# A change to a kernel

A Trainium2 kernel in raw Bass. Each change is traced through the code before it is run; then its result is given, and at the end why.

## The inputs

The reference program's inputs, by name, type and shape:

~~~text
L0_attn_x: float32 [2, 2048, 256]
L0_attn_query_proj: float32 [16, 16, 256]
L0_attn_key_proj: float32 [16, 16, 256]
L0_attn_value_proj: float32 [16, 64, 256]
L0_attn_output_proj: float32 [256, 16, 64]
L0_ffn_w_gate: float32 [704, 256]
L0_ffn_w_up: float32 [704, 256]
L0_ffn_w_down: float32 [256, 704]
L0_c: float32 [2, 256]
L0_wmod: float32 [256, 1536]
~~~

## The kernel

This version passes the check below. Parts that the changes do not touch are left out, as marked.

~~~python
import concourse.bass as bass
from concourse import mybir
from contextlib import ExitStack
F32 = mybir.dt.float32
F16 = mybir.dt.float16
BF16 = mybir.dt.bfloat16
I32 = mybir.dt.int32
F32R = mybir.dt.float32r
ALU = mybir.AluOpType
ACT = mybir.ActivationFunctionType
AX = mybir.AxisListType
B, N, D, H, VD, F = 2, 2048, 256, 16, 64, 704
HV = H * VD
P = 128
NT = N // P
EPS = 1e-5
BELOW_ONE = 1.0 - 2.0 ** -24
SNAP = 1.5 * 2.0 ** 22
EXPONENT = 0x7F800000
SQUARE = (2.0 ** 23 / 12.0) ** 0.5
FLOOR = 5461.0 * 1024.0
LEAST = 1e-30
GROUP = 4
NG = NT // GROUP
JT = H * NT
JG = JT // GROUP
UNITS = 2 * JT
LAG = 7
ERING = 8
EARLY = 9
FCH = 6
TILES = B * NT
QUADS = TILES // GROUP
V_AT, E_AT = 98272, 163808
WV_AT, WO_AT, OST_AT, VP_AT, WGU_AT, WQ_AT, WK_AT = 90080, 81888, 73696, 67552, 56288, 54240, 52192
HI_AT, ST_AT = 48096, 35808
class Tally:
    def __init__(self, sem, step=1):
        self.sem, self.step = sem, step
    def past(self, k):
        return self.sem, self.step * (k + 1)
class Own:
    def __init__(self, sem):
        self.sem, self.n = sem, 0
    def next(self):
        self.n += 1
        return self.sem, self.n
# ... lines 48 to 57 left out
        table, last = {}, [None] * 4
        for use, q in order:
# ... lines 60 to 64 left out
def adaln_block(nc, x, cT, wmod, wq, wk, wv, wo, wgu, wd, out):
    ctx = ExitStack()
    with ctx:
        def sb(name, shape, dt=F32):
            return ctx.enter_context(nc.sbuf_tensor(name, shape, dt))
        def place(name, shape, at, dt=F32):
            return nc.alloc_sbuf_tensor_at(name, shape, dt, offset=at)
        def tally(name, step=1):
            return Tally(ctx.enter_context(nc.semaphore(name)), step)
        def own(name):
            return Own(ctx.enter_context(nc.semaphore(name)))
        pe, act, dve, pool, sp = nc.tensor, nc.scalar, nc.vector, nc.gpsimd, nc.sync
        qk_d = nc.dram_tensor("qk_parts", [B, 2, 2, 256, N], F16).ap()
        o_d = nc.dram_tensor("o_heads", [B, 2, HV, N], F32).ap()
        rows_d = nc.dram_tensor("mod_rows", [4, B, D], F32).ap()
# ... lines 80 to 101 left out
        ost = place("ost", [P, 1024], OST_AT)
        ost_hi = place("ost_hi", [P, 1024], OST_AT + 4096, F32R)
        vp = place("vp", [P, 3, GROUP, 2, VD], VP_AT)
        nm = sb("nm", [P, 4, GROUP, 2])
        ssum = sb("ssum", [P, 4, GROUP, 2])
        dlt = sb("dlt", [P, 4, GROUP, 2])
        cor = sb("cor", [P, 4, GROUP, 2])
# ... lines 109 to 126 left out
        slot = [ctx.enter_context(nc.psum_tensor(f"slot{i}", [P, 1024], F32)) for i in range(3)]
        acc = ctx.enter_context(nc.psum_tensor("acc", [P, 1024], F32))
        quarter = [slot[2][:, 0:512], slot[2][:, 512:1024], acc[:, 0:512], acc[:, 512:1024]]
        def region(tensor, at, *shape):
            size = 1
            for s in shape:
                size *= s
            v = tensor[:, at:at + size]
            if len(shape) == 2:
                return v.rearrange("p (a b) -> p a b", b=shape[1])
            if len(shape) == 3:
                return v.rearrange("p (a b c) -> p a b c", b=shape[1], c=shape[2])
            return v
        def blocks(ap):
            return ap.rearrange("p (a b) -> p a b", b=16)
        def wide(ap, nb):
            return ap.unsqueeze(2).to_broadcast([P, nb, 16])
# ... lines 144 to 160 left out
        xn_r = region(e_sb, 0, NG, GROUP, D)
        part_r = [e_sb[:, at:at + 2048].bitcast(F16).rearrange("p (r a n) -> p r a n", r=4, a=2) for at in (8192, 10240)]
        wsq = [region(e_sb, 12288, 2, 256), region(e_sb, 12800, 2, 256)]
        x_t = x.rearrange("(b t p) d -> b p t d", p=P, t=NT)
        out_t = out.rearrange("(t p) d -> t p d", p=P)
        wm_d = wmod.rearrange("(k p) n -> p k n", p=P)
        v_v = v_sb[:, :].rearrange("p (t n) -> p t n", n=HV)
        e_v = e_sb[:, :].rearrange("p (r n) -> p r n", n=N)
        o_r = place("o_r", [P, 2, 2, 8, 256], V_AT, F32R)
        upper = place("upper", [P, 8, HV], V_AT + 8192 * 4, F32R)
# ... lines 171 to 192 left out
        tp = slot[2]
        proj = [slot[i][:, 0:D] for i in range(3)] + [acc[:, 0:D]] * (TILES - 3)
        def down_at(i):
            return acc[:, 512:512 + D] if i + 1 < TILES else acc[:, 0:D]
        def mix_range(i):
            return 0 if 0 <= i - 3 < TILES else F, F + D if 0 <= i - 1 < TILES else F
        got_c, got_mod, got_mod2 = tally("got_c", 16), tally("got_mod", 16), tally("got_mod2", 16)
        got_qkw, got_wv, got_wo = tally("got_qkw", 32), tally("got_wv", 16), tally("got_wo", 16)
# ... lines 201 to 203 left out
        stack_in = [tally(f"stack_in{s}", 128) for s in range(2)]
        o_out = tally("o_out", 64)
        o_in = [tally(f"o_in{s}", 32) for s in range(2)]
        x_in = [tally(f"x_in{s}", 16) for s in range(2)]
        out_out = [tally(f"out_out{s}", 16) for s in range(3)]
        made_ident, made_half, rstd_made, wv_low = tally("made_ident"), tally("made_half"), tally("rstd_made"), tally("wv_low")
        diff_made, vp_made = tally("diff_made"), tally("vp_made")
        wsq_made, root_made = tally("wsq_made"), tally("root_made")
        wo_split, wd_folded, spread = tally("wo_split"), tally("wd_folded"), tally("spread")
        head_split = tally("head_split")
        input_made, in_scaled, hid_scaled = tally("input_made"), tally("in_scaled"), tally("hid_scaled")
        pool_own = own("pool_own")
        c_exp, wqk_high, wv_high, tok_out = tally("c_exp"), tally("wqk_high"), tally("wv_high"), tally("tok_out")
        part_high, v_act, gu_turned = tally("part_high"), tally("v_act"), tally("gu_turned")
        dn_turned, exped, cor_made, took_high = tally("dn_turned"), tally("exped"), tally("cor_made"), tally("took_high")
        wgu_high, wdb_high, xq_high, hq_high = tally("wgu_high"), tally("wdb_high"), tally("xq_high"), tally("hq_high")
        silu_made, mix_squared, zx_made = tally("silu_made"), tally("mix_squared"), tally("zx_made")
        c_silu, mod_cols, xn_made, var_made = tally("c_silu"), tally("mod_cols"), tally("xn_made"), tally("var_made")
        part_low, wqk_low, tok_low, v_dve = tally("part_low"), tally("wqk_low"), tally("tok_low"), tally("v_dve")
        most_made, ratio_made, even_made = tally("most_made"), tally("ratio_made"), tally("even_made")
        lines_made = tally("lines_made")
        rows_read, rows_made, gu_quant, dn_quant = tally("rows_read"), tally("rows_made"), tally("gu_quant"), tally("dn_quant")
        maxed, took_low = tally("maxed"), tally("took_low")
        wgu_low, wdb_low, x2_made, moments = tally("wgu_low"), tally("wdb_low"), tally("x2_made"), tally("moments")
        var2_made, hid_mul, out_made = tally("var2_made"), tally("hid_mul"), tally("out_made")
        mix_normal, mix_added, mix_snapped = tally("mix_normal"), tally("mix_added"), tally("mix_snapped")
        xq_low, hq_low = tally("xq_low"), tally("hq_low")
        dve_own = own("dve_own")
        mod_mm, rows_mm, tok_turned, qk_mm = tally("mod_mm"), tally("rows_mm"), tally("tok_turned"), tally("qk_mm")
        v_mm, gu_turn, dn_turn, scored = tally("v_mm"), tally("gu_turn"), tally("dn_turn"), tally("scored")
        half_attended = tally("half_attended")
        attended, bound_mm, proj_mm, x_turned = tally("attended"), tally("bound_mm"), tally("proj_mm"), tally("x_turned")
        gate_mm, up_mm, h_turned, down_mm = tally("gate_mm"), tally("up_mm"), tally("h_turned"), tally("down_mm")
        rstd2_made = tally("rstd2_made")
        uses, last_uses = bank_uses()
        def values_copied(b, i, c):
            if i < EARLY:
                return v_act.past(b * (NT + EARLY) + 2 * i + c)
            return v_dve.past(b * (NT - EARLY) + i - EARLY) if c else v_act.past(b * (NT + EARLY) + EARLY + i)
        def quarter_read(use):
            kind, n = use
            if kind == "qk":
                return part_low.past(n)
            if kind == "v":
                tile, c = divmod(n, 2)
                return values_copied(*divmod(tile, NT), c)
            if kind == "rows":
                return rows_read.past(n)
            if kind == "gu":
                return gu_turned.past(n)
            return dn_turned.past((0, 2, 3, 5)[n])
        def quarter_of(b, kind, n):
            return quarter[uses[b][kind, n][0]]
        def normalised(b, g):
            return xn_made.past(b * NG + g)
        def load_x(b, g):
            sp.dma_start(x_v[:, g * GROUP:(g + 1) * GROUP, :],
                         x_t[b][:, g * GROUP:(g + 1) * GROUP, :]).then_inc(got_x[g].sem, 16)
        def load_qk_weights():
            sp.dma_start(wq_s[:, :, :], wq.rearrange("(k p) n -> p k n", p=P)).then_inc(got_qkw.sem, 16)
            sp.dma_start(wk_s[:, :, :], wk.rearrange("(k p) n -> p k n", p=P)).then_inc(got_qkw.sem, 16)
        def load_stack(b, h):
            s = h % 2
            if h >= 2:
                sp.wait_ge(*scored.past(b * UNITS + 2 * ((h - 2) * NT + NT - 1) + 1))
            rows = slice(h * 16, h * 16 + 16)
            q, k = qk_d[b, 0, :, rows, :], qk_d[b, 1, :, rows, :]
            odd = q.rearrange("a r (f c n) -> c a r f n", c=2, n=512)
            for c in range(2):
                for t in range(2):
                    at = c * 64 + t * 32
                    sp.dma_start(stq[at:at + 32, s, :].rearrange("p (f n) -> p f n", n=512),
                                 odd[c]).then_inc(stack_in[s].sem, 16)
                    sp.dma_start(stk[at:at + 32, s, :], k[t:t + 1].to_broadcast([2, 16, N])).then_inc(stack_in[s].sem, 16)
        def store_head(b, h):
            sp.wait_ge(*head_split.past(4 * (b * H + h) + 3))
            for part, src in enumerate((ost_hi[:, :].bitcast(F32), ost[:, :])):
                for half in range(2):
                    sp.dma_start(o_d[b, part, h * VD:(h + 1) * VD, half * 1024:(half + 1) * 1024],
                                 src[half * VD:(half + 1) * VD, :]).then_inc(o_out.sem, 16)
        def load_heads(u):
            b, r = divmod(u, NT // 2)
            if u >= 2:
                sp.wait_ge(*proj_mm.past(2 * u - 3))
            sp.wait_ge(*o_out.past(b * H + H - 1))
            for part in range(2):
                sp.dma_start(o_r[:, u % 2, part].bitcast(F32),
                             o_d[b, part, :, r * 256:(r + 1) * 256].rearrange("(c p) n -> p c n", p=P)).then_inc(o_in[u % 2].sem, 16)
        def load_tokens(q):
            b, r = divmod(q, NG)
            if q >= 2:
                sp.wait_ge(*x2_made.past(GROUP * q - GROUP - 1))
            sp.dma_start(xi_r[q % 2], x_t[b][:, r * GROUP:(r + 1) * GROUP, :]).then_inc(x_in[q % 2].sem, 16)
        def sync_program():
# ... lines 298 to 305 left out
            for b in range(B):
                if b:
                    sp.wait_ge(*attended.past(b * JT - 1))
                    for i in range(2):
                        sp.dma_start(wd_r[i], wd[i * P:(i + 1) * P, :]).then_inc(got_wd.sem, 16)
# ... lines 311 to 325 left out
                if b == 0:
                    sp.wait_ge(*rows_made.past(0))
                    for t, v in enumerate(row_order):
                        sp.dma_start(rows_d[v], mrow[32 * t:32 * t + B, :]).then_inc(rows_out.sem, 16)
                for j in range(JT + LAG):
                    if j == NT and b == 0:
                        sp.wait_ge(*rows_out.past(0))
                        for v, t in enumerate((ga, sbr, cb1, gb)):
                            sp.dma_start(t[:, :, :], rows_d[v:v + 1].to_broadcast([P, B, D])).then_inc(got_rows.sem, 16)
                    if j == ERING and b == B - 1:
                        sp.wait_ge(*v_mm.past(2 * B * NT - 1))
                        sp.dma_start(wo_s[:, :, :], wo.rearrange("(k p) n -> p k n", p=P)).then_inc(got_wo.sem, 16)
                    if j == JT - 8 and b + 1 < B:
                        sp.wait_ge(*vp_made.past(b * JG + JG - 4))
                        for g in range(NG):
                            load_x(b + 1, g)
                    if j in (JT - 8, JT - 4) and b == B - 1:
                        q = (j - JT + 8) // 4
                        sp.wait_ge(*vp_made.past(b * JG + JG - 4 + q))
                        load_heads(q)
                    if j == JT and b == B - 1:
                        sp.wait_ge(*vp_made.past(b * JG + JG - 2))
                        for q in range(2):
                            load_tokens(q)
# ... lines 350 to 366 left out
        def products(o, pairs):
            for n, (xl, xh, wl, wh) in enumerate(pairs):
                for m, (a, w) in enumerate(((xh, wh), (xh, wl), (xl, wh))):
                    mm = pe.matmul(o, a, w, start=(n == 0 and m == 0), stop=(n == len(pairs) - 1 and m == 2))
            return mm
        def idle_turns(o, n):
            for _ in range(n):
                pe.transpose(o[:, 0:P], ident[:, :], ident[:, :])
        def turn_tokens(b, g):
            z = slot[g % 2]
            pe.wait_ge(*normalised(b, g))
            if g >= 2:
                pe.wait_ge(*tok_out.past(b * NG + g - 2))
            elif b:
                pe.wait_ge(*exped.past(b * UNITS - 1))
            elif g == 1:
                pe.wait_ge(*ratio_made.past(0))
            if b == 0 and g == 0:
                pe.wait_ge(*made_ident.past(1))
            for k in range(2):
                for i in range(GROUP):
                    mm = pe.transpose(z[:, k * 512 + i * P:k * 512 + (i + 1) * P],
                                      xn_r[:, g, i, k * P:(k + 1) * P], ident[:, :])
            mm.then_inc(tok_turned.sem)
        def take_quarter(b, kind, n):
            q, before = uses[b][kind, n]
            if before:
                pe.wait_ge(*quarter_read(before))
            elif b == 0 and q < 2:
                pe.wait_ge(*mod_cols.past(0))
            elif b and q < 2:
                pe.wait_ge(*exped.past(b * UNITS - 1))
            elif b:
                pe.wait_ge(*(took_low if q == 2 else took_high).past(b * H - 1))
            return quarter[q]
        def bounds():
            pe.wait_ge(*wsq_made.past(0))
            pe.wait_ge(*most_made.past(0))
            for o in range(2):
                for r in range(2):
                    at = 4 * o + 2 * r
                    for k in range(2):
                        mm = pe.matmul(slot[1][:, at:at + 2], wsq[o][:, k, r * P:(r + 1) * P], most[:, 0, k, :],
                                       start=(k == 0), stop=(k == 1))
            mm.then_inc(bound_mm.sem)
        def queries_keys(b, g, r):
            w_lo, w_hi = (wq_lo, wq_hi) if r < 2 else (wk_lo, wk_hi)
            rows = r % 2
            o = take_quarter(b, "qk", (b * NG + g) * 4 + r)
            products(o, [(w_lo[:, k, rows * P:(rows + 1) * P], w_hi[:, k, rows * P:(rows + 1) * P],
                          hT_lo[g][:, k, :], hT_hi[g][:, k, :]) for k in range(2)]).then_inc(qk_mm.sem)
        def values(b, i, c):
            g, m = divmod(i, GROUP)
            o = take_quarter(b, "v", 2 * (b * NT + i) + c)
            products(o, [(hT_lo[g][:, k, m * P:(m + 1) * P], hT_hi[g][:, k, m * P:(m + 1) * P],
                          wv_lo[:, k, c * 512:(c + 1) * 512], wv_hi[:, k, c * 512:(c + 1) * 512])
                         for k in range(2)]).then_inc(v_mm.sem)
        def mod_rows_pe():
            pe.wait_ge(*got_mod2.past(0))
            pe.wait_ge(*lines_made.past(0))
            o = take_quarter(0, "rows", 0)
            for k in range(2):
                for t, v in enumerate(row_order):
                    mm = pe.matmul(o[32 * t:32 * t + 32, 0:D], lines[:, k].rearrange("p a b -> p (a b)"),
                                   wm[:, k, 512 + v * D:512 + (v + 1) * D], start=(k == 0), stop=(k == 1))
            mm.then_inc(rows_mm.sem)
        def turn_gate_up():
            pe.wait_ge(*gu_quant.past(1))
            for n in range(6):
                k, lo = n // 3, n % 3 * 4
                o = take_quarter(0, "gu", n)
                for j in range(min(4, 11 - lo)):
                    mm = pe.transpose(o[:, j * P:(j + 1) * P], wgu_r[:, lo + j, k * P:(k + 1) * P], ident[:, :])
                mm.then_inc(gu_turn.sem)
        def turn_down():
            pe.wait_ge(*dn_quant.past(1))
            for n in range(4):
                dt, lo, m = n // 2, (0, 4)[n % 2], (4, 2)[n % 2]
                o = take_quarter(1, "dn", n)
                for j in range(m):
                    w = min(P, F - (lo + j) * P)
                    mm = pe.transpose(o[0:w, j * P:(j + 1) * P],
                                      wd_r[dt][:, (lo + j) * P:(lo + j) * P + w], ident[:, :])
                mm.then_inc(dn_turn.sem)
        def prepare_pe(b):
            if b == 0:
                turn_tokens(0, 0)
                bounds()
                idle_turns(acc, 14)
            for g in range(NG):
                pe.wait_ge(*tok_low.past(b * NG + g))
# ... lines 458 to 472 left out
            if b:
                turn_down()
            else:
                turn_gate_up()
        def scores(b, j, half):
            h, i = divmod(j, NT)
            u = 2 * j + half
            s = u % 3
            if half == 0 and i == 0:
                pe.wait_ge(*stack_in[h % 2].past(b * (H // 2) + h // 2))
            if u >= 3:
                pe.wait_ge(*exped.past(b * UNITS + u - 3))
            elif s < 2:
                pe.wait_ge(*tok_out.past(b * NG + 2 + s))
            else:
                for q in range(2):
                    pe.wait_ge(*quarter_read(last_uses[b][q]))
            for c in range(2):
                for side in range(2):
                    mm = pe.matmul(slot[s][side * VD:(side + 1) * VD, c * 512:(c + 1) * 512],
                                   stk[c * 64:c * 64 + 64, h % 2, i * P + side * VD:i * P + (side + 1) * VD],
                                   stq[c * 64:c * 64 + 64, h % 2, half * 512:half * 512 + 512], start=True, stop=True)
            mm.then_inc(scored.sem)
        def attend(b, n):
            pair, step = divmod(n, 4)
            j = 2 * pair + step % 2
            last = step >= 2
            h, i = divmod(j, NT)
            g, gi = divmod(j, GROUP)
            if step == 0 and gi == 0:
                pe.wait_ge(*vp_made.past(b * JG + g))
            if step == 0 and i == 0 and h:
                pe.wait_ge(*took_low.past(b * H + h - 1))
                pe.wait_ge(*took_high.past(b * H + h - 1))
            elif step == 0 and i == 0:
                for q in range(2, 4):
                    pe.wait_ge(*quarter_read(last_uses[b][q]))
            if step == 2:
                pe.wait_ge(*half_attended.past(b * JT // 2 + pair))
            for side in range(2):
                c = (pair + last + side) % 2
                rows = slice(side * 64, side * 64 + 64)
                for half in range(2):
                    n0 = half * 1024 + c * 512
                    mm = pe.matmul(acc[half * VD:(half + 1) * VD, c * 512:(c + 1) * 512], vp[rows, g % 3, gi, half, :],
                                   e_v[rows, j % ERING, n0:n0 + 512], start=(i == 0 and not last),
                                   stop=(i == NT - 1 and last))
            if step == 1:
                mm.then_inc(half_attended.sem)
            if last:
                mm.then_inc(attended.sem)
        def project(i):
            u, r = divmod(i, 2)
            b = i // NT
            if r == 0:
                pe.wait_ge(*o_in[u % 2].past(u // 2))
            if i % NT == 0:
                pe.wait_ge(*wo_split.past(8 * b + 7))
            if i < 3:
                pe.wait_ge(*exped.past(B * UNITS - 1))
            elif i == 3:
                pe.wait_ge(*took_low.past(B * H - 1))
            else:
                pe.wait_ge(*x2_made.past(i - 1))
            products(proj[i], [(o_r[:, u % 2, 1, c, r * P:(r + 1) * P], o_r[:, u % 2, 0, c, r * P:(r + 1) * P],
                                wo_lo[b][:, c, :], wo_hi[b][:, c, :]) for c in range(8)]).then_inc(proj_mm.sem)
        def turn_x(i):
            pe.wait_ge(*in_scaled.past(i))
            if i:
                pe.wait_ge(*xq_low.past(i - 1))
            else:
                pe.wait_ge(*took_high.past(B * H - 1))
            for k in range(2):
                mm = pe.transpose(acc[:, 768 + k * P:768 + (k + 1) * P],
                                  mix_q[:, (i + 1) % 2, F + k * P:F + (k + 1) * P], ident[:, :])
            mm.then_inc(x_turned.sem)
        def down(i):
            b = i // NT
            pe.wait_ge(*hq_low.past(i))
            if i % NT == 0:
                pe.wait_ge(*wdb_low.past(b))
            if i == TILES - 1:
                pe.wait_ge(*x2_made.past(TILES - 1))
            elif i:
                pe.wait_ge(*out_made.past(i - 1))
            products(down_at(i), [(hqT_lo[:, i % 2, c, :], hqT_hi[i % 2][:, c // 2, c % 2 * P:(c % 2 + 1) * P], wdb_lo[b][:, c, :],
                                            wdb_hi[b][:, c, :]) for c in range(FCH)]).then_inc(down_mm.sem)
        def turn_h(i):
            pe.wait_ge(*hid_scaled.past(i))
            if i:
                pe.wait_ge(*hq_low.past(i - 1))
            else:
                pe.wait_ge(*x2_made.past(2))
            for c in range(FCH):
                mm = pe.transpose(tp[:, c * P:(c + 1) * P], mix_q[:, (i + 3) % 2, c * P:(c + 1) * P], ident[:, :])
            mm.then_inc(h_turned.sem)
        def gate_up(i):
            pe.wait_ge(*xq_low.past(i))
            if i:
                pe.wait_ge(*hid_mul.past(i - 1))
                pe.wait_ge(*silu_made.past(i - 1))
            else:
                pe.wait_ge(*wgu_low.past(1))
                pe.wait_ge(*x2_made.past(1))
            for w in range(2):
                for c in range(2):
                    n0 = w * F + c * 352
                    mm = products(gu[w][:, c * 512:c * 512 + 352],
                                  [(xqT_lo[:, i % 2, k, :], xqT_hi[:, i % 2, k, :], wgu_lo[:, k, n0:n0 + 352],
                                    wgu_hi[k][:, n0:n0 + 352]) for k in range(2)])
                mm.then_inc((up_mm if w else gate_mm).sem)
        def tensor_program():
            pe.wait_ge(*made_ident.past(1))
            idle_turns(acc, 26)
            pe.wait_ge(*got_mod.past(0))
            pe.wait_ge(*c_silu.past(0))
            for j in range(4):
                for k in range(2):
                    mm = pe.matmul(slot[2][:, 2 * j:2 * j + 2], wm[:, k, j * P:(j + 1) * P], sc4[:, 1, k, :],
                                   start=(k == 0), stop=(k == 1))
            mm.then_inc(mod_mm.sem)
            idle_turns(acc, 6)
            for b in range(B):
                prepare_pe(b)
                for j in range(JT + LAG):
                    if j == JT + 3 and b == B - 1:
                        project(0)
                        project(1)
                    jv = j - LAG
                    begins = jv > 0 and jv % NT == 0
                    for half in range(2):
                        if j < JT:
                            scores(b, j, half)
                        if jv >= 0 and not begins:
                            attend(b, 2 * jv + half)
                    if begins:
                        attend(b, 2 * jv)
                        attend(b, 2 * jv + 1)
                    if j < NT - EARLY:
                        for c in range(2):
                            values(b, EARLY + j, c)
                    if b + 1 < B and j in (JT + 3, JT + 5):
                        turn_tokens(b + 1, (j - JT) // 2 - 1)
            project(2)
            for i in range(2, TILES + 4):
                if i <= TILES + 1:
                    turn_x(i - 2)
                if 4 <= i <= TILES + 2:
                    turn_h(i - 4)
                if i == TILES + 2:
                    pe.wait_ge(*hid_mul.past(TILES - 1))
                    idle_turns(slot[0], 30)
                    turn_h(TILES - 1)
                if i + 1 < TILES:
                    project(i + 1)
                if i <= TILES + 1:
                    gate_up(i - 2)
                if i >= 4:
                    down(i - 4)
        def high(dst, src):
            return act.copy(dst, src)
        def take_tokens(b, g):
            z = slot[g % 2]
            act.wait_ge(*tok_turned.past(b * NG + g))
            if b == 0 and g == 0:
                act.wait_ge(*mod_cols.past(0))
            if b and g < 2:
                act.wait_ge(*attended.past(b * JT - 6 + g))
            for dst in (hT[g], hT_hi[g]):
                for k in range(2):
                    ins = act.activation(dst[:, k, :], z[:, k * 512:(k + 1) * 512], ACT.Identity,
                                         bias=sa[:, k, b:b + 1], scale=a1[:, k, b:b + 1])
            ins.then_inc(tok_out.sem)
        def part_act(b, g, r):
            n = (b * NG + g) * 4 + r
            act.wait_ge(*qk_mm.past(n))
            if g >= 2 or b:
                act.wait_ge(*part_out[g % 2][r].past((b * NG + g) // 2 - 1))
            if n == 0:
                act.wait_ge(*even_made.past(0))
            act.activation(part_r[g % 2][:, r, 0, :], quarter_of(b, "qk", n), ACT.Copy,
                           scale=even[:, r // 2, r % 2, b:b + 1]).then_inc(part_high.sem)
        def take_values_act(b, i):
            if i == 0:
                act.wait_ge(*normalised(b, NG - 1))
            if b == 0 and i == 4:
                act.wait_ge(*rows_mm.past(0))
            if b == 0 and i == 10:
                act.wait_ge(*rows_made.past(0))
            if b == 0 and i == 12:
                act.wait_ge(*rows_out.past(0))
            for c in range(2 if i < EARLY else 1):
                n = 2 * (b * NT + i) + c
                act.wait_ge(*v_mm.past(n))
                act.copy(v_sb[:, i * HV + c * 512:i * HV + (c + 1) * 512], quarter_of(b, "v", n)).then_inc(v_act.sem)
        def prepare_act(b):
            if b == 0:
# ... lines 670 to 674 left out
                take_tokens(0, 0)
            else:
                act.wait_ge(*attended.past(b * JT - 1))
            for g in range(NG):
                for r in range(4):
# ... lines 680 to 689 left out
            if b == 0:
                for n in range(6):
                    k, lo = n // 3, n % 3 * 4
                    m = min(4, 11 - lo)
                    act.wait_ge(*gu_turn.past(n))
                    act.copy(wguT[:, k, lo * P:(lo + m) * P], quarter_of(b, "gu", n)[:, 0:m * P]).then_inc(gu_turned.sem)
            else:
                for n in range(4):
                    dt, lo = n // 2, (0, 4)[n % 2]
                    o = quarter_of(b, "dn", n)
                    act.wait_ge(*dn_turn.past(n))
                    for j, r, c in ((0, P, 4),) if lo == 0 else ((0, P, 1), (1, VD, 1)):
                        act.copy(wdT[0:r, lo + j:lo + j + c, dt * P:(dt + 1) * P],
                                 o[0:r, j * P:(j + c) * P].rearrange("p (a b) -> p a b", b=P)).then_inc(dn_turned.sem)
        def exponent(b, j, half):
            g, i = divmod(j, GROUP)
            u = 2 * j + half
            act.wait_ge(*maxed.past(b * UNITS + u))
            if half == 0 and j >= ERING:
                act.wait_ge(*attended.past(b * JT + j - ERING))
            act.activation(e_v[:, j % ERING, half * 1024:(half + 1) * 1024], slot[u % 3][:, :], ACT.Exp,
                           bias=nm[:, g % 4, i, half:half + 1], accum_out=ssum[:, g % 4, i, half:half + 1]).then_inc(exped.sem)
        def attend_act(b):
            act.wait_ge(*v_mm.past(2 * (b * NT + EARLY) - 1))
            for p in range(2):
                for r in range(4):
                    act.wait_ge(*part_out[p][r].past(b * NG // 2 + 1))
            for j in range(JT + LAG):
                jv = j - LAG
                if j == ERING - 2:
                    act.wait_ge(*v_mm.past(2 * (b * NT + 3 * GROUP) - 1))
                if j == ERING - 1:
                    act.wait_ge(*v_mm.past(2 * (b * NT + NT) - 1))
                if b + 1 < B and j in (JT + 4, JT + 6):
                    take_tokens(b + 1, (j - JT) // 2 - 2)
                for half in range(2):
                    if half == 1 and jv >= 0 and jv % NT == NT - 1:
                        h = jv // NT
                        act.wait_ge(*attended.past(b * JT + jv))
                        if b * H + h >= 1:
                            act.wait_ge(*o_out.past(b * H + h - 1))
                        act.copy(ost[:, 512:1024], acc[:, 512:1024]).then_inc(took_high.sem)
                    if j < JT:
                        exponent(b, j, half)
                    if half == 0 and j < NT - EARLY:
                        take_values_act(b, EARLY + j)
                    if half == 0 and j % GROUP == 0 and GROUP <= j <= JT:
                        g = j // GROUP - 1
                        act.wait_ge(*diff_made.past(b * JG + g))
                        act.activation(cor[:, g % 4], dlt[:, g % 4], ACT.Exp).then_inc(cor_made.sem)
                if j == JT + 2 and b == B - 1:
                    act.wait_ge(*vp_made.past(B * JG - 1))
                    for k in range(2):
                        high(wgu_hi[k][:, :], wguT[:, k, :]).then_inc(wgu_high.sem)
                    stretch(0)
                    square(1)
                    stretch(1)
        def split_down_act(b):
            act.wait_ge(*wd_folded.past(b * FCH + FCH - 1))
            high(wdb_hi[b][:, :, :], wdb[b][:, :, :]).then_inc(wdb_high.sem)
        def square(i):
            lo, hi = mix_range(i)
            act.wait_ge(*mix_normal.past(i - 1))
            act.activation(mix_sq[:, lo:hi], mix_n[:, lo:hi], ACT.Square, scale=SQUARE).then_inc(mix_squared.sem)
        def stretch(i):
            act.wait_ge(*rstd2_made.past(i))
            if i:
                act.wait_ge(*input_made.past(i - 1))
            act.activation(zx, x2_r[:, i % 7, :], ACT.Identity, bias=shift[:, i % 2:i % 2 + 1],
                           scale=rstd[:, i % 2, 0:1]).then_inc(zx_made.sem)
        def take_x(i):
            act.wait_ge(*x_turned.past(i))
            if i >= 2:
                act.wait_ge(*up_mm.past(i - 2))
            high(xqT_hi[:, i % 2].rearrange("p a b -> p (a b)"), acc[:, 768:1024]).then_inc(xq_high.sem)
        def take_h(i):
            act.wait_ge(*h_turned.past(i))
            if i >= 2:
                act.wait_ge(*down_mm.past(i - 2))
            high(hqT_hi[i % 2], tp[:, 0:768].rearrange("p (a b) -> p a b", b=D)).then_inc(hq_high.sem)
        def silu(i):
            act.wait_ge(*gate_mm.past(i))
            if i >= 2:
                act.wait_ge(*hid_mul.past(i - 2))
            act.activation(sg[:, i % 2, :].rearrange("p (a b) -> p a b", b=352),
                           gu[0][:, :].rearrange("p (a b) -> p a b", b=512)[:, :, 0:352], ACT.Silu).then_inc(silu_made.sem)
        def scalar_program():
            act.dma_start(sc4[:, 0], cT).then_inc(got_c.sem, 16)
            act.dma_start(wm[:, :, 0:512], wm_d[:, :, 0:512]).then_inc(got_mod.sem, 16)
            act.wait_ge(*got_c.past(0))
            act.activation(sc4[:, 1], sc4[:, 0], ACT.Exp, scale=-1.0).then_inc(c_exp.sem)
            for b in range(B):
                prepare_act(b)
                attend_act(b)
            act.wait_ge(*attended.past(B * JT - 1))
            for i in range(2, TILES + 4):
                if i <= TILES + 1:
# ... lines 787 to 799 left out
        def low(eng, dst, full, hi):
            return eng.tensor_tensor(dst, full, hi.bitcast(F32), ALU.subtract)
        def settle(ins):
            sem, n = dve_own.next()
            ins.then_inc(sem)
            dve.wait_ge(sem, n)
        def stats(b, g):
            dve.wait_ge(*got_x[g].past(b))
            for i in range(GROUP):
                ins = dve.bn_stats(st6[:, g, i, :], x_v[:, g * GROUP + i, :])
            settle(ins)
            for i in range(GROUP):
                ins = dve.bn_aggr(mv[:, g, i, :], st6[:, g, i, :])
            settle(ins)
            dve.tensor_scalar(ve[:, g, :], mv[:, g, :, 1], EPS, None, ALU.add).then_inc(var_made.sem)
        def normalise(b, g):
            dve.wait_ge(*rstd_made.past(b * NG + g))
            if b:
                dve.wait_ge(*attended.past(b * JT - 8 + g // 2))
            for i in range(GROUP):
                ins = dve.tensor_scalar(xn_r[:, g, i, :], x_v[:, g * GROUP + i, :], mv[:, g, i, 0:1],
                                        rstd[:, g, i:i + 1], ALU.subtract, ALU.mult)
            ins.then_inc(xn_made.sem)
        def low_tokens(b, g):
            dve.wait_ge(*tok_out.past(b * NG + g))
            low(dve, hT_lo[g][:, :, :], hT[g], hT_hi[g][:, :, :]).then_inc(tok_low.sem)
        def weight_step(b, n):
# ... lines 827 to 833 left out
            if n == 0 and b == 1:
                dve.wait_ge(*got_wd.past(0))
                dve.wait_ge(*o_out.past(H - 1))
            if s == 0:
                ins = dve.tensor_reduce(amax, blocks(src), AX.X, ALU.max, apply_absolute_value=True)
# ... lines 839 to 852 left out
            else:
                dve.tensor_tensor(blocks(src), blocks(xn), wide(scale, nb), ALU.mult).then_inc((dn_quant if b else gu_quant).sem)
                return
            settle(ins)
        def mod_rows_dve():
            o = quarter_of(0, "rows", 0)
            dve.wait_ge(*rows_mm.past(0))
            dve.tensor_copy(mrow[64:96, :], o[64:96, 0:D])
            dve.tensor_scalar(mrow[96:128, :], o[96:128, 0:D], 1.0, None, ALU.add)
            sign, size, gate, src = tmp[0:64, 0, :], tmp[0:64, 1, :], mrow[0:64, :], o[0:64, 0:D]
            settle(dve.tensor_scalar(sign, src, 0.0, 2.0, ALU.is_ge, ALU.mult))
            dve.scalar_tensor_tensor(size, sign, -1.0, src, ALU.add, ALU.mult).then_inc(rows_read.sem)
            dve.wait_ge(*rows_read.past(0))
            settle(dve.tensor_scalar(size, size, 0.25, None, ALU.max))
            dve.scalar_tensor_tensor(gate, sign, -1.0, size, ALU.add, ALU.mult).then_inc(rows_made.sem)
        def level():
            dve.wait_ge(*bound_mm.past(0))
            settle(dve.tensor_scalar(bound[:, :, :, :], slot[1][:, 0:8].rearrange("p (o r b) -> p o r b", r=2, b=B),
                                     LEAST, None, ALU.max))
            settle(dve.reciprocal(even[:, 1], bound[:, 1]))
            dve.tensor_tensor(bound[:, 0], bound[:, 0], even[:, 1], ALU.mult).then_inc(ratio_made.sem)
            dve.wait_ge(*root_made.past(0))
            settle(dve.tensor_scalar(bound[:, 0].bitcast(I32), bound[:, 1].bitcast(I32), EXPONENT, None, ALU.bitwise_and))
            dve.reciprocal(even[:, 1], bound[:, 0])
            dve.tensor_scalar(even[:, 0], bound[:, 0], 0.25, None, ALU.mult).then_inc(even_made.sem)
            dve.wait_ge(*even_made.past(0))
        def part_dve(b, g, r):
            n = (b * NG + g) * 4 + r
            dve.wait_ge(*part_high.past(n))
            dve.scalar_tensor_tensor(part_r[g % 2][:, r, 1, :], quarter_of(b, "qk", n), even[:, r // 2, r % 2, b:b + 1],
                                     part_r[g % 2][:, r, 0, :], ALU.mult, ALU.subtract).then_inc(part_low.sem)
        def take_values_dve(b, i):
            tile = b * NT + i
            dve.wait_ge(*v_mm.past(2 * tile + 1))
            if b == 0 and i == 12:
                dve.wait_ge(*rows_out.past(0))
            if b == 0 and i == 13:
                dve.wait_ge(*gu_turn.past(5))
            if b and i == 10:
                dve.wait_ge(*dn_turn.past(3))
            dve.tensor_copy(v_sb[:, i * HV + 512:(i + 1) * HV], quarter_of(b, "v", 2 * tile + 1)).then_inc(v_dve.sem)
        def prepare_dve(b):
            if b == 0:
# ... lines 896 to 903 left out
                stats(0, 2)
            step = 0
            for g in range(NG):
                for r in range(4):
# ... lines 908 to 910 left out
                        low_tokens(0, 1)
                        stats(0, 3)
                    if b == 0 and g == 0 and r == 3:
                        normalise(0, 3)
                    if b == 0 and g == NG - 1:
                        weight_step(b, step)
                        step += 1
                if g + 2 < NG:
                    low_tokens(b, g + 2)
            for s in range(step, 18):
                if b == 0 and s == 13:
                    mod_rows_dve()
                weight_step(b, s)
        def maximum(b, j, half):
            g, i = divmod(j, GROUP)
            u = 2 * j + half
            dve.wait_ge(*scored.past(b * UNITS + u))
            dve.tensor_reduce(nm[:, g % 4, i, half:half + 1], slot[u % 3][:, :], AX.X, ALU.max, negate=True).then_inc(maxed.sem)
        def attend_dve(b):
            for j in range(JT + LAG):
                jv = j - LAG
                for half in range(2):
                    if j < JT:
                        maximum(b, j, half)
                if jv >= 0 and jv % NT == NT - 1:
                    h = jv // NT
                    dve.wait_ge(*attended.past(b * JT + jv))
                    if b * H + h >= 1:
                        dve.wait_ge(*o_out.past(b * H + h - 1))
                    dve.tensor_copy(ost[:, 0:512], acc[:, 0:512]).then_inc(took_low.sem)
                if j < NT - EARLY:
                    take_values_dve(b, EARLY + j)
                if j == JT + 2 and b + 1 < B:
                    stats(b + 1, 0)
                    stats(b + 1, 1)
                    normalise(b + 1, 0)
                    normalise(b + 1, 1)
                    stats(b + 1, 2)
                    low_tokens(b + 1, 0)
                    stats(b + 1, 3)
                    normalise(b + 1, 2)
                if j == JT + 6 and b + 1 < B:
                    low_tokens(b + 1, 1)
                    normalise(b + 1, 3)
                if j == JT + 2 and b == B - 1:
                    dve.wait_ge(*wgu_high.past(1))
                    dve.wait_ge(*attended.past(B * JT - 5))
                    dve.wait_ge(*got_rows.past(0))
                    for i in range(2):
                        token_moments(i)
                        low(dve, wgu_lo[:, i, :], wguT[:, i, :], wgu_hi[i][:, :]).then_inc(wgu_low.sem)
                    mix_normalise(1)
                    mix_snap(1)
        def token_moments(i):
            q, r = divmod(i, GROUP)
            x2 = x2_r[:, i % 7, :]
            dve.wait_ge(*proj_mm.past(i))
# ... lines 968 to 976 left out
        def hidden_product(i):
            dve.wait_ge(*up_mm.past(i))
            dve.wait_ge(*silu_made.past(i))
            dve.tensor_tensor(mix[:, 0:F].rearrange("p (a b) -> p a b", b=352),
                              sg[:, i % 2, :].rearrange("p (a b) -> p a b", b=352),
                              gu[1][:, :].rearrange("p (a b) -> p a b", b=512)[:, :, 0:352], ALU.mult).then_inc(hid_mul.sem)
# ... lines 983 to 999 left out
        def mix_snap(i):
            lo, hi = mix_range(i)
            dve.wait_ge(*mix_squared.past(i - 1))
            dve.scalar_tensor_tensor(mix_n[:, lo:hi], mix_sq[:, lo:hi], FLOOR, mix_n[:, lo:hi],
                                     ALU.add, ALU.add).then_inc(mix_added.sem)
            dve.wait_ge(*mix_added.past(i - 1))
            dve.scalar_tensor_tensor(mix_n[:, lo:hi], mix_sq[:, lo:hi], FLOOR, mix_n[:, lo:hi],
                                     ALU.add, ALU.subtract, reverse1=True).then_inc(mix_snapped.sem)
        def low_x(i):
            dve.wait_ge(*xq_high.past(i))
            low(dve, xqT_lo[:, i % 2].rearrange("p a b -> p (a b)"), acc[:, 768:1024],
                xqT_hi[:, i % 2].rearrange("p a b -> p (a b)")).then_inc(xq_low.sem)
        def low_h(i):
            dve.wait_ge(*hq_high.past(i))
            low(dve, hqT_lo[:, i % 2].rearrange("p (a c) b -> p a (c b)", a=3), tp[:, 0:768].rearrange("p (a b) -> p a b", b=D),
                hqT_hi[i % 2]).then_inc(hq_low.sem)
        def finish(i):
            dve.wait_ge(*down_mm.past(i))
            if i >= 3:
                dve.wait_ge(*out_out[i % 3].past(i // 3 - 1))
            dve.tensor_tensor(outb[:, i % 3, :], x2_r[:, i % 7, :], down_at(i), ALU.add).then_inc(out_made.sem)
        def split_down_dve(b):
            dve.wait_ge(*wdb_high.past(b))
            low(dve, wdb_lo[b][:, :, :], wdb[b][:, :, :], wdb_hi[b][:, :, :]).then_inc(wdb_low.sem)
# ... lines 1024 to 1065 left out
        def inverse_root(b, g):
            pool.wait_ge(*var_made.past(b * NG + g))
            if b == 0 and g == 0:
                pool.wait_ge(*made_half.past(0))
            pool.tensor_tensor(rstd[:, g, :], ve[:, g, :], mhalf[:, :], ALU.pow).then_inc(rstd_made.sem)
        def fold_wo(b, c):
            if b == 0 and c == 0:
                pool.wait_ge(*got_wo.past(0))
                pool.wait_ge(*got_rows.past(0))
            w = wo_s if b else wo_x
            sem, n = pool_own.next()
            pool.tensor_tensor(w[:, c, :], wo_s[:, c, :], ga[:, b, :], ALU.mult).then_inc(sem)
            pool.wait_ge(sem, n)
            sem, n = pool_own.next()
            pool.tensor_copy(wo_hi[b][:, c, :], w[:, c, :]).then_inc(sem)
            pool.wait_ge(sem, n)
            low(pool, wo_lo[b][:, c, :], w[:, c, :], wo_hi[b][:, c, :]).then_inc(wo_split.sem)
        def split_head(b, h, p):
            if p == 0:
                pool.wait_ge(*took_low.past(b * H + h))
                pool.wait_ge(*took_high.past(b * H + h))
            part = slice(p * 256, (p + 1) * 256)
            sem, n = pool_own.next()
            pool.tensor_copy(ost_hi[:, part], ost[:, part]).then_inc(sem)
            pool.wait_ge(sem, n)
            low(pool, ost[:, part].bitcast(F32R), ost[:, part], ost_hi[:, part]).then_inc(head_split.sem)
        def fold_wd(b, c):
            if b == 0 and c == 0:
                pool.wait_ge(*dn_turned.past(5))
            pool.tensor_tensor(wdb[b][:, c, :], wdT[:, c, :], gb[:, b, :], ALU.mult).then_inc(wd_folded.sem)
        def prepare_pool(b):
            if b == 0:
                inverse_root(0, 1)
                pool.wait_ge(*ratio_made.past(0))
                pool.tensor_tensor(bound[:, 1], bound[:, 0], quarter4[:, :, :], ALU.pow).then_inc(root_made.sem)
                for g in range(2, NG):
                    inverse_root(b, g)
                pool.wait_ge(*wv_high.past(0))
                for k in range(2):
                    for c in range(0, HV, 256):
                        ins = low(pool, wv_lo[:, k, c:c + 256], wv_s[:, k, c:c + 256], wv_hi[:, k, c:c + 256])
                ins.then_inc(wv_low.sem)
        def attend_pool(b):
            for j in range(JT + LAG):
                g = j // GROUP - 1
                s = g % 4
                if j % GROUP == 0 and GROUP <= j <= JT:
                    pool.wait_ge(*cor_made.past(b * JG + g))
                    sem, n = pool_own.next()
                    pool.tensor_tensor(wsum[:, s], cor[:, s], ssum[:, s], ALU.mult).then_inc(sem)
                    pool.wait_ge(sem, n)
                    sem, n = pool_own.next()
# ... lines 1118 to 1127 left out
                    if g >= 3:
                        pool.wait_ge(*attended.past(b * JT + GROUP * (g - 3) + GROUP - 1))
                    if h == 0:
                        for c in range(2):
                            pool.wait_ge(*values_copied(b, i0 + GROUP - 1, c))
                    if g == 0:
                        pool.wait_ge(*(dn_quant if b else gu_quant).past(1))
                    pool.tensor_tensor(
                        vp[:, g % 3],
                        v_v[:, i0:i0 + GROUP, h * VD:(h + 1) * VD].unsqueeze(2).to_broadcast([P, GROUP, 2, VD]),
                        fac[:, s].unsqueeze(3).to_broadcast([P, GROUP, 2, VD]), ALU.mult).then_inc(vp_made.sem)
                if j % GROUP == GROUP - 1 and j < JT:
                    g, s = j // GROUP, j // GROUP % 4
                    pool.wait_ge(*maxed.past(b * UNITS + 2 * j + 1))
                    if g >= 4:
                        pool.wait_ge(*cor_made.past(b * JG + g - 4))
                    pool.tensor_tensor(dlt[:, s, :, 0], nm[:, s, :, 1], nm[:, s, :, 0], ALU.subtract)
                    sem, n = pool_own.next()
                    pool.tensor_tensor(dlt[:, s, :, 1], nm[:, s, :, 0], nm[:, s, :, 1], ALU.subtract).then_inc(sem)
                    pool.wait_ge(sem, n)
                    pool.tensor_scalar(dlt[:, s], dlt[:, s], 0.0, None, ALU.min).then_inc(diff_made.sem)
                if j == JT + 2 and b + 1 < B:
                    for g in range(NG):
# ... lines 1151 to 1182 left out
        def spread_input(i):
            pool.wait_ge(*zx_made.past(i))
            pool.tensor_tensor(zx, zx, cb1[:, i // NT, :], ALU.mult).then_inc(spread.sem)
            pool.wait_ge(*spread.past(i))
            if i:
                pool.wait_ge(*mix_normal.past(i - 1))
            pool.tensor_tensor(mix[:, F:F + D], zx, sbr[:, i // NT, :], ALU.add).then_inc(input_made.sem)
# ... lines 1190 to 1202 left out
        def gpsimd_program():
# ... lines 1204 to 1214 left out
            for b in range(B):
                prepare_pool(b)
                attend_pool(b)
            pool.wait_ge(*attended.past(B * JT - 1))
            inverse_root2(2)
            for i in range(2, TILES + 3):
# ... lines 1221 to 1234 left out
_OUT = (B * N, D)
def kernel(**inputs):
# ... lines 1237 to 1254 left out
    for name, v in laid.items():
        v = _np.ascontiguousarray(v)
        arrays[f"in_{name}"] = v
        args.append(nc.dram_tensor(f"in_{name}", v.shape, _mybir.dt.from_np(v.dtype), kind="ExternalInput").ap())
    args.append(nc.dram_tensor("out_0", _OUT, _mybir.dt.float32, kind="ExternalOutput").ap())
# ... lines 1260 to 1263 left out
~~~

## The check

Each version is built for the chip and then run in the instruction-level simulator with its race detector on. The run must end, and the outputs must be finite and agree with the reference within bounds. A version can fail by a data race, a semaphore race, a deadlock, NaN or inf, wrong values, a read of memory that it has not written, or a refusal by the build. The simulator fills memory that was never written with NaN and refuses most reads of bytes that still belong to an earlier tile.

## Change 1, to the kernel above

~~~diff
--- before.py
+++ after.py
@@ -397,7 +397,7 @@
             elif b and q < 2:
                 pe.wait_ge(*exped.past(b * UNITS - 1))
             elif b:
-                pe.wait_ge(*(took_low if q == 2 else took_high).past(b * H - 1))
+                pe.wait_ge(*took_high.past(b * H - 1))
             return quarter[q]
         def bounds():
             pe.wait_ge(*wsq_made.past(0))
@@ -531,7 +531,7 @@
             if i < 3:
                 pe.wait_ge(*exped.past(B * UNITS - 1))
             elif i == 3:
-                pe.wait_ge(*took_low.past(B * H - 1))
+                pe.wait_ge(*took_high.past(B * H - 1))
             else:
                 pe.wait_ge(*x2_made.past(i - 1))
             products(proj[i], [(o_r[:, u % 2, 1, c, r * P:(r + 1) * P], o_r[:, u % 2, 0, c, r * P:(r + 1) * P],
@@ -599,15 +599,15 @@
                         project(0)
                         project(1)
                     jv = j - LAG
-                    begins = jv > 0 and jv % NT == 0
+                    ends = jv % NT == NT - 1
                     for half in range(2):
                         if j < JT:
                             scores(b, j, half)
-                        if jv >= 0 and not begins:
+                        if jv >= 0 and not ends:
                             attend(b, 2 * jv + half)
-                    if begins:
-                        attend(b, 2 * jv)
-                        attend(b, 2 * jv + 1)
+                        if jv >= 0 and ends and half == 0:
+                            attend(b, 2 * jv)
+                            attend(b, 2 * jv + 1)
                     if j < NT - EARLY:
                         for c in range(2):
                             values(b, EARLY + j, c)
@@ -723,20 +723,22 @@
                 if b + 1 < B and j in (JT + 4, JT + 6):
                     take_tokens(b + 1, (j - JT) // 2 - 2)
                 for half in range(2):
-                    if half == 1 and jv >= 0 and jv % NT == NT - 1:
+                    if half == 0 and jv >= 0 and jv % NT == NT - 1:
                         h = jv // NT
                         act.wait_ge(*attended.past(b * JT + jv))
                         if b * H + h >= 1:
                             act.wait_ge(*o_out.past(b * H + h - 1))
-                        act.copy(ost[:, 512:1024], acc[:, 512:1024]).then_inc(took_high.sem)
+                        act.copy(ost[:, 512:1024], acc[:, 512:1024])
+                        act.wait_ge(*took_low.past(b * H + h))
+                        act.copy(ost[:, 256:512], acc[:, 256:512]).then_inc(took_high.sem)
+                    if half == 0 and j % GROUP == 0 and GROUP <= j <= JT:
+                        g = j // GROUP - 1
+                        act.wait_ge(*diff_made.past(b * JG + g))
+                        act.activation(cor[:, g % 4], dlt[:, g % 4], ACT.Exp).then_inc(cor_made.sem)
                     if j < JT:
                         exponent(b, j, half)
                     if half == 0 and j < NT - EARLY:
                         take_values_act(b, EARLY + j)
-                    if half == 0 and j % GROUP == 0 and GROUP <= j <= JT:
-                        g = j // GROUP - 1
-                        act.wait_ge(*diff_made.past(b * JG + g))
-                        act.activation(cor[:, g % 4], dlt[:, g % 4], ACT.Exp).then_inc(cor_made.sem)
                 if j == JT + 2 and b == B - 1:
                     act.wait_ge(*vp_made.past(B * JG - 1))
                     for k in range(2):
@@ -932,12 +934,12 @@
                 for half in range(2):
                     if j < JT:
                         maximum(b, j, half)
-                if jv >= 0 and jv % NT == NT - 1:
-                    h = jv // NT
-                    dve.wait_ge(*attended.past(b * JT + jv))
-                    if b * H + h >= 1:
-                        dve.wait_ge(*o_out.past(b * H + h - 1))
-                    dve.tensor_copy(ost[:, 0:512], acc[:, 0:512]).then_inc(took_low.sem)
+                    if half == 0 and jv >= 0 and jv % NT == NT - 1:
+                        h = jv // NT
+                        dve.wait_ge(*attended.past(b * JT + jv))
+                        if b * H + h >= 1:
+                            dve.wait_ge(*o_out.past(b * H + h - 1))
+                        dve.tensor_copy(ost[:, 0:256], acc[:, 0:256]).then_inc(took_low.sem)
                 if j < NT - EARLY:
                     take_values_dve(b, EARLY + j)
                 if j == JT + 2 and b + 1 < B:
~~~

### Trace

1. Hunks in order.
 - `take_quarter`: for b=1, quarter 2 (`acc[:, 0:512]`) now waits `took_high` instead of `took_low`.
 - `project`: i==3, which writes `acc[:, 0:D]`, waits `took_high(B*H-1)`.
 - `tensor_program`: the paired attends move from `jv % NT == 0`, after both scores, to `jv % NT == NT-1`, between `scores(j,0)` and `scores(j,1)`.
 - `attend_act`: the drain moves from half 1 to half 0, adds a wait on `took_low` and a copy of columns 256:512, and increments `took_high` on that second copy. The `cor` activation moves ahead of `exponent(j,0)`.
 - `attend_dve`: the drain moves from after both maxima to after `maximum(j,0)` and shrinks to columns 0:256.

2. Guards on `acc` come first. ScalarE runs `act.wait_ge(*took_low.past(b * H + h))` before the copy carrying `took_high`. Thus `took_high` = n+1 implies that the DVE copy of head n is complete. Could the earlier 512:1024 copy be unfinished when `took_high` rises? The Trainium skill's PSUM page calls ScalarE's queue strict FIFO, and its PE counterpart is not involved. The architecture is a stream of ordered ACT instructions, and the increment sits on the later engine instruction itself, not on a nop. Both copies have the same engine, the first is twice as wide and issued earlier, and a wait for another engine stands between them. No second writer of these bytes appears between the two copies.
 For b=1, `took_high.past(H-1)` needs 16, hence `took_low` at 16. Quarter 3 is the bank of the first copy and quarter 2 holds both narrow copies. Project(3) needs `took_high` 32, hence `took_low` 32. Both removed waits are implied.

3. Does a PSUM bank collide? `acc` is 4 KiB, two banks: columns 0:512 and 512:1024. After the head's final attend, DVE reads bank one while ScalarE reads bank two. The ScalarE read of 256:512 is in the DVE's bank and quadrants, but starts only after `took_low`. PE writes next in `attend` with step 0, i 0, h>0, behind both `took_low` and `took_high` of h-1. These are the two waits that close it for every inner head.

4. PE arithmetic. At j=6, jv=-1 and Python gives -1 % 16 = 15, so `ends` is true, but both branches require `jv >= 0`: nothing issued. At j=7, jv=0: n=0 after scores half 0, n=1 after half 1, as before. At j=22, jv=15: n=30 and 31 are pair 7, steps 2 and 3, which finish j=14 and 15; `attended` reaches 16. At j=23, jv=16: n=32 begins head 1 and n=33 follows `scores(23,1)`. The last, j=262, has n=510, 511 in the half 0 trip; no scores exist. Every n from 0 to 511 is issued once and in the old order.

5. Suspicion: a cycle at j=22? PE `scores(22,0)` is u=44 and waits exp 41, from (20,1). DVE maximum 44 follows, then waits `attended` 16. PE gives it right after scores 44, with no need of exp 44. ScalarE stands before exponent 44, waits the same value and then `took_low`; DVE supplies that before maximum 45. PE `scores(22,1)` needs exp 42, done. At j=23 scores 46 needs exp 43, done; attend 32 needs both takes, which lie ahead of exponent 44; scores 47 then needs exp 44, which is free. The chain advances.

6. The added earliness of `o_out` waits: at j=38, h=1, both engines wait `o_out(0)`. That needs head 0's four Pool splits and `store_head`. The placement of the splits and stores is left out. What is newly withheld during this block is scored 79, maximum 77, and exponent 76. Printed Pool loop waits on `maxed` come at j = 3 mod 4 (79 is next, previously also withheld by the DVE block); `load_stack` waits scored values at j=16k-1, namely 31 or 47. Neither set contains a newly withheld value.

7. Moved `cor`: at j=4 it waits diff_made(0), which Pool makes at j=3 from `maxed` 8 increments (u=7). Scores 7 needs exp 4, already issued; value copies at j=0..2 precede too. At j=24 it waits diff(5): Pool j=23, maximum 47, scores 47 needing exp 44; ScalarE has issued 44 to 47 before j=24. Pool before that built vp(4) at j=20, needing attended(7). At j=256 group 63 needs maximum 511, scores 511 and exp 508: present. Does any of these depend on exponent(j,0)? None does.

8. Data behind the moved `cor_made`: Pool reads `ssum` of group g after it. The group's last accumulator is exponent(j-1,1), still earlier in ScalarE's FIFO than `cor`. The activation itself reads only `dlt`, guarded by `diff_made`. Reuse of `cor[g%4]`: the wait on diff_made(g) puts Pool far beyond its read of group g-4. The first reuse of `ssum`, at j=4g+16, has even more waits ahead of it than before.

9. Bytes of `ost`: DVE 0:256, ScalarE 256:512 and 512:1024 cover all 1024 columns. Each writer waits `o_out(h-1)` first; ScalarE's wait covers its added piece. Pool `split_head` waits both takes before reading. Operands are fp32 PSUM reads to SBUF, legal for both engines.

10. Tail of b=0. At j=262 ScalarE does `take_tokens(1,1)` first; PE turned it at j=261, needing the DVE's normalise(1,1) from j=258. DVE's low_tokens(1,0) needs ScalarE at j=260. None of these needs `took` of the last head. For the last batch, project(0), project(1) and the j=258 work likewise precede the drain and use slots; turn_x(0) waits `took_high`.

11. Weighing: the riskiest new access is ScalarE's read of `acc[:, 256:512]` beside the DVE copy, closed by `act.wait_ge(*took_low.past(b * H + h))`; it also carries the dropped waits. The remaining doubt is in unseen Pool and SP placements. A pass is the forecast.

Verdict before the run: it passes the check (chance of passing: 88 in 100).

### Result

The version passed the check. It also gave the right result on a Trainium2 chip.

## Why change 1 passed

A near version failed with a data race:

~~~text
PsumBankConflict: PSUM bank conflict (core 0): PE WRITE(acc) and the earlier PE WRITE(acc) both use PSUM bank 6, partitions 0-31, and nothing orders them: the earlier instruction is PE instruction #715 and engine PE is only synchronized with PE instructions through #708. PSUM collision: two Tensor Engine matmuls from different row tiles (stationary operands at SBUF partitions 64 and 0, tiling mode 64x64) write the same PSUM bank quadrant (partitions 0-63 and 0-63) without ordering. The PE array runs different row tiles of one tiling mode concurrently; on trn2 this is NRT error 1004 (PSUM_COLLISION) at 4 or more fp32 columns per matmul and silently wrong sums at 1-2 columns.
[cut]
~~~

From that version to this one (the hunks that bear on the fault; 4 others are left out):

~~~diff
--- before.py
+++ after.py
@@ -232,5 +232,5 @@
         mod_mm, rows_mm, tok_turned, qk_mm = tally("mod_mm"), tally("rows_mm"), tally("tok_turned"), tally("qk_mm")
         v_mm, gu_turn, dn_turn, scored = tally("v_mm"), tally("gu_turn"), tally("dn_turn"), tally("scored")
-        half_attended, front_attended = tally("half_attended"), tally("front_attended")
+        half_attended = tally("half_attended")
         attended, bound_mm, proj_mm, x_turned = tally("attended"), tally("bound_mm"), tally("proj_mm"), tally("x_turned")
         gate_mm, up_mm, h_turned, down_mm = tally("gate_mm"), tally("up_mm"), tally("h_turned"), tally("down_mm")
@@ -522,28 +522,4 @@
             if last:
                 mm.then_inc(attended.sem)
-        def attend_part(b, n, part):
-            pair, step = divmod(n, 4)
-            j = 2 * pair + step % 2
-            last = step >= 2
-            h, i = divmod(j, NT)
-            g, gi = divmod(j, GROUP)
-            if step == 2 and part == 0:
-                pe.wait_ge(*front_attended.past(b * H + h))
-            if step == 2 and part == 1:
-                pe.wait_ge(*half_attended.past(b * JT // 2 + pair))
-            for side in range(2):
-                c = (pair + last + side) % 2
-                rows = slice(side * 64, side * 64 + 64)
-                at = c * 512 + part * 256
-                for half in range(2):
-                    n0 = half * 1024 + at
-                    mm = pe.matmul(acc[half * VD:(half + 1) * VD, at:at + 256], vp[rows, g % 3, gi, half, :],
-                                   e_v[rows, j % ERING, n0:n0 + 256], start=False, stop=(i == NT - 1 and last))
-            if step == 1 and part == 0:
-                mm.then_inc(front_attended.sem)
-            if step == 1 and part == 1:
-                mm.then_inc(half_attended.sem)
-            if last and part == 1:
-                mm.then_inc(attended.sem)
         def project(i):
             u, r = divmod(i, 2)
@@ -623,19 +599,14 @@
                         project(0)
                         project(1)
+                    jv = j - LAG
+                    ends = jv % NT == NT - 1
                     for half in range(2):
-                        n = 2 * (j - LAG) + half
-                        left = 2 * NT - 1 - n % (2 * NT)
                         if j < JT:
                             scores(b, j, half)
-                        if n < 0 or left == 0:
-                            continue
-                        if left in (1, 2, 3):
-                            attend_part(b, n, 1)
-                        else:
-                            attend(b, n)
-                        if left in (2, 3, 4):
-                            attend_part(b, n + 1, 0)
-                        if left == 1:
-                            attend(b, n + 1)
+                        if jv >= 0 and not ends:
+                            attend(b, 2 * jv + half)
+                        if jv >= 0 and ends and half == 0:
+                            attend(b, 2 * jv)
+                            attend(b, 2 * jv + 1)
                     if j < NT - EARLY:
                         for c in range(2):
~~~

The easiest place to break was `acc` at the step 1 to step 2 boundary of a pair. In `attend`, `c = (pair + last + side) % 2` swaps the bank each 64-row side writes. For pair 7, step 1 side 1 (rows 64 up) writes columns 0:512, and step 2 side 0 (rows 0 up) writes the same bank. `pe.wait_ge(*half_attended.past(b * JT // 2 + pair))` separates them, and `half_attended` rises only on step 1's last matmul. The new call order keeps n = 29, 30, 31 whole and in sequence.

The near version cut steps 0 to 2 of each head's last pair into two 256-column parts. It issued `attend_part` for step 1 part 1, then step 2 part 0, which waited only for `front_attended`, raised by step 1 part 0. Step 1 part 1 stayed unordered with step 2 part 0: other columns, same bank, other row tile. The message names bank 6, stationary partitions 64 and 0, and synchronization only through #708; these two parts are the likely pair. The deciding rule stands in the message and in the Trainium skill on PSUM: different row tiles may not write one bank quadrant at once.

The drain is ordered too: `act.wait_ge(*took_low.past(b * H + h))` keeps ScalarE off the bank DVE reads and lets `took_high` imply `took_low`.

The trace in hindsight. Steps 2 to 4 carried the forecast: `took_high` implies `took_low`, the two engines do not meet in a bank, and the attends keep their order with 30 and 31 as steps 2 and 3. The gap is that PE against PE was never tested: step 4 shows the order kept but never names the row tiles or `half_attended`, and issue order alone would not suffice between row tiles. Step 6 rested partly on left-out Pool and SP placements, and step 11 kept that as its doubt; the pass settles it for the simulator, and the stated chip result shows a right output there.

To carry over. When matmuls accumulating into a shared PSUM bank from two row tiles are split or moved, check that the wait at each bank swap covers every earlier write to that bank by the other row tile, including writes to other columns.
